# A change to a kernel

A Trainium2 kernel in raw Bass. Each change is traced through the code before it is run; then its result is given, and at the end why.

## The inputs

From the reference program:

~~~python
kernel_name = 'mk_flamingo_gated_d1_seqx_r2_90e205'
~~~

The reference program's inputs, by name, type and shape:

~~~text
x: float32 [4, 1024, 512]
ctx_1024: float32 [4, 1024, 512]
mask_Bx1xSxS2_ik1: int32 [4, 1, 1024, 1024]
g_xattn: float32 [1]
g_ffn: float32 [1]
L0_xattn_adj: float32 [1024, 1024]
L0_xattn_Wq: float32 [512, 512]
L0_xattn_bq: float32 [512]
L0_xattn_Wk: float32 [512, 512]
L0_xattn_bk: float32 [512]
L0_xattn_Wv: float32 [512, 512]
L0_xattn_bv: float32 [512]
L0_xattn_Wo: float32 [512, 512]
L0_xattn_bo: float32 [512]
L0_ffn_cn_w1: float32 [512, 512]
L0_ffn_cn_b1: float32 [512]
L0_ffn_cn_w2: float32 [512, 256]
L0_ffn_cn_b2: float32 [256]
L0_ffn_cn_w3: float32 [256, 128]
L0_ffn_cn_b3: float32 [128]
L0_ffn_cn_w4: float32 [128, 1]
L0_ffn_cn_b4: float32 [1]
L0_ffn_gc_w1: float32 [512, 256]
L0_ffn_gc_b1: float32 [256]
L0_ffn_gc_w2: float32 [256, 128]
L0_ffn_gc_b2: float32 [128]
L0_ffn_gc_w3: float32 [128, 1]
L0_ffn_gc_b3: float32 [1]
L0_ffn_adaptive_range: float32 [1]
~~~

## The kernel

This version passes the check below. Parts that the changes do not touch are left out, as marked.

~~~python
from contextlib import ExitStack
from dataclasses import dataclass
from typing import Any
import numpy as np
import concourse.bass as bass
from concourse import mybir
P = 128
F32 = mybir.dt.float32
F32R = mybir.dt.float32r
I32 = mybir.dt.int32
ALU = mybir.AluOpType
ACT = mybir.ActivationFunctionType
B, S, E, H = 4, 1024, 512, 16
D = E // H
TOK = B * S
ET = E // P
HPG = P // D
CH = 512
NCH = TOK // CH
TT = CH // P
# ... lines 21 to 23 left out
QB = 256
# ... lines 25 to 31 left out
SB_K0 = SB_V0 + 4096
# ... lines 33 to 35 left out
SB_ST = SB_WO + 16384
SB_REST = SB_ST + 8192
SB_SMALL = SB_END - 1536
ds = bass.ds
def wait(eng, sem, value):
    if isinstance(value, int) and value <= 0:
        return
    eng.wait_ge(sem, value)
# ... lines 44 to 49 left out
        self.nc, self.offset, self.end = nc, offset, end
    def __call__(self, name, shape, dt=F32):
        size = 4 * int(np.prod(shape[1:]))
        at, self.offset = self.offset, self.offset + (size + 31) // 32 * 32
        assert self.offset <= self.end, (name, self.offset, self.end)
        return self.nc.alloc_sbuf_tensor_at(name, shape, dt, offset=at)
# ... lines 56 to 116 left out
    for part, tile in enumerate((w.hi, w.lo)):
# ... lines 118 to 123 left out
def three_pass(pe, acc, w_hi, w_lo, r_hi, r_lo, first, last):
    pe.matmul(acc, w_hi, r_hi, start=first, stop=False)
    pe.matmul(acc, w_lo, r_hi, start=False, stop=False)
    return pe.matmul(acc, w_hi, r_lo, start=False, stop=last)
def project_phase(nc, x, ctxT, WqT, bq, WkT, bk, WvT, bv, adj, mask, q_parts, k_parts, v_all, ident, am, k_first, q_first, v_first, stored, v_stored, small, g_xattn, g_ffn):
    with ExitStack() as ctx:
        low, outputs = Placer(nc, SB_Q1, SB_REST), Placer(nc, SB_REST, SB_REST + 24576)
        sb = Placer(nc, SB_REST + 24576, SB_SMALL)
        def sem(name):
            return ctx.enter_context(nc.semaphore(name))
# ... lines 134 to 154 left out
        acc = ctx.enter_context(nc.psum_tensor("p_acc", [P, 4, CH], F32))
        x_t = ctx.enter_context(nc.psum_tensor("p_x_t", [P, ET, CH], F32))
        w_loaded = [sem(f"p_w_loaded{n}") for n in range(3)]
# ... lines 158 to 261 left out
        def _(pe):
# ... lines 263 to 271 left out
            def chunk(c, first):
                cs = (c_hi, c_lo)
                xs = (xT_hi, xT_lo)
                for m in range(4):
                    w = lambda part, t: (w_hi, w_lo)[part][:, 0, t, m * P:(m + 1) * P]
                    product(c, m, w, lambda part, t: cs[part][:, t, :]).then_inc(acc_ready, 1)
# ... lines 278 to 286 left out
                for m in range(4):
                    w = lambda part, t: cs[part][:, t, m * P:(m + 1) * P]
                    product(c, 4 + m, w, lambda part, t: (w_hi, w_lo)[part][:, 1, t, :]).then_inc(acc_ready, 1)
# ... lines 290 to 293 left out
                for m in range(4):
                    w = lambda part, t: (w_hi, w_lo)[part][:, 2, t, m * P:(m + 1) * P]
                    product(c, 8 + m, w, lambda part, t: xs[part][:, t, :]).then_inc(acc_ready, 1)
# ... lines 297 to 300 left out
        def _(act):
            for t in range(ET):
                act.dma_start(w_raw[0][:, t, :], WkT[t * P:(t + 1) * P, :]).then_inc(wk_tile_loaded[t], 16)
            for t in range(ET):
                act.wait_ge(c_tile_loaded[t], 16)
                act.activation(c_hi[:, t, :], c_raw[:, t, :], ACT.Copy).then_inc(c_hi_ready, 1)
                act.wait_ge(wk_tile_loaded[t], 16)
                act.activation(w_hi[:, 0, t, :], w_raw[0][:, t, :], ACT.Copy).then_inc(w_hi_ready, 1)
            def split_context(c):
                act.wait_ge(c_loaded, 16 * c)
                wait(act, acc_ready, NACC * c - 4)
                act.activation(c_hi[:], c_raw[:], ACT.Copy).then_inc(c_hi_ready, ET)
            def split_weight(n):
                act.wait_ge(w_loaded[n], 16)
                act.activation(w_hi[:, n], w_raw[n][:], ACT.Copy, scale=INV_SQRT_D if n == 2 else 1.0).then_inc(w_hi_ready, ET)
# ... lines 316 to 319 left out
            def high_parts(c, n0, bias):
                for m in range(4):
                    wait(act, stored[m], 64 * c + (32 if n0 else 0))
                    act.wait_ge(acc_ready, NACC * c + n0 + m + 1)
                    act.activation(out_hi[:, m, :], acc[:, (n0 + m) % 4, :], ACT.Identity,
                                   bias=bias[:, m:m + 1]).then_inc(hi_ready, 1)
            def chunk(c, more):
                high_parts(c, 0, bias_k)
                for t in range(ET):
                    act.wait_ge(xT_ready, 4 * c + t + 1)
                    act.activation(xT_hi[:, t, :], x_t[:, t, :], ACT.Copy).then_inc(xT_hi_ready, 1)
# ... lines 331 to 341 left out
        def _(dve):
# ... lines 343 to 352 left out
            def norm_apply(c):
                dve.wait_ge(rstd_ready, c + 1)
                wait(dve, xT_ready, 4 * c)
# ... lines 356 to 359 left out
            def split_context(c):
                dve.wait_ge(c_hi_ready, ET * (c + 1))
                dve.tensor_tensor(c_lo[:], c_raw[:], c_hi[:].bitcast(F32), ALU.subtract).then_inc(c_lo_ready, ET)
            def split_weight(n):
                dve.wait_ge(w_hi_ready, ET * (n + 1))
                dve.scalar_tensor_tensor(w_lo[:, n], w_raw[n][:], INV_SQRT_D if n == 2 else 1.0, w_hi[:, n].bitcast(F32),
                                         ALU.mult, ALU.subtract).then_inc(w_lo_ready, ET)
            for t in range(ET):
                dve.wait_ge(c_hi_ready, t + 1)
                dve.tensor_tensor(c_lo[:, t, :], c_raw[:, t, :], c_hi[:, t, :].bitcast(F32), ALU.subtract).then_inc(c_lo_ready, 1)
                dve.wait_ge(w_hi_ready, t + 1)
                dve.tensor_tensor(w_lo[:, 0, t, :], w_raw[0][:, t, :], w_hi[:, 0, t, :].bitcast(F32), ALU.subtract).then_inc(w_lo_ready, 1)
# ... lines 372 to 378 left out
            def low_parts(c, n0, h0, bias):
                for m in range(4):
                    wait(dve, stored[m], 64 * c + (32 if n0 else 0))
                    dve.wait_ge(hi_ready, 8 * c + h0 + m + 1)
                    dve.scalar_tensor_tensor(out_lo[:, m, :], acc[:, (n0 + m) % 4, :], bias[:, m:m + 1],
                                             out_hi[:, m, :].bitcast(F32), ALU.add, ALU.subtract).then_inc(acc_read, 1)
            def chunk(c, more):
                low_parts(c, 0, 0, bias_k)
                for t in range(ET):
                    dve.wait_ge(xT_hi_ready, 4 * c + t + 1)
                    dve.tensor_tensor(xT_lo[:, t, :], x_t[:, t, :], xT_hi[:, t, :].bitcast(F32), ALU.subtract).then_inc(xT_lo_ready, 1)
                wait(dve, v_stored, 16 * c)
                for m in range(4):
                    dve.wait_ge(acc_ready, NACC * c + 4 + m + 1)
                    dve.tensor_tensor(v_out[:, m, :], acc[:, m, :], bv_rows[:], ALU.add).then_inc(acc_read, 1)
# ... lines 394 to 402 left out
def attention_phase(nc, x, adj, mask, small, small_arrays, bo, WoT, cn_w1, q_parts, k_parts, v_all, ident, am, k_first, q_first, v_first, stored, v_stored,
# ... lines 404 to 419 left out
    with ExitStack() as ctx:
        def sem(name):
            return ctx.enter_context(nc.semaphore(name))
# ... lines 423 to 429 left out
        sb = Placer(nc, SB_REST, SB_SMALL)
# ... lines 431 to 472 left out
        o_stored, rinv_stored = weighted.o_stored, weighted.rinv_stored
# ... lines 474 to 482 left out
        def parts(p, r):
# ... lines 484 to 499 left out
        def _(sp):
# ... lines 501 to 504 left out
            def load_small():
                b1, b2, b3, b4, w4, gb1, gb2, gb3, gw3, adaptive_range = small_arrays
                with nc.allow_non_contiguous_dma(reason="a bias of one element per partition"):
# ... lines 508 to 511 left out
                    sp.dma_start(small.w4_col[:], w4).then_inc(small_loaded, 16)
                    sp.dma_start(small.gw3_col[:], gw3).then_inc(small_loaded, 16)
            def load_v(G):
                b, g = G // GPB, G % GPB
                wait(sp, pv_ready, NQB * (G - 1))
# ... lines 517 to 519 left out
            def store_o(n):
                b, g, qb = n // BPB, n // NQB % GPB, n % NQB
                sp.wait_ge(o_ready, n + 2)
                sp.dma_start(weighted.o_all[g * P:(g + 1) * P, b * S + qb * QB:b * S + (qb + 1) * QB], o_sb[:, n % 2]).then_inc(o_stored[n % 2], 16)
            def store_rinv(G):
                sp.wait_ge(rinvT_ready, G + 1)
                sp.dma_start(weighted.rinv_all[G], rinvT[:]).then_inc(rinv_stored, 16)
            def load_masks(b, t):
                n = KT * (b - 1) + t
                wait(sp, am_built, n - 1)
                sp.dma_start(m_raw[:, t % 2, :], mask[b * S + t * P:b * S + (t + 1) * P, :]).then_inc(m_loaded[t % 2], 16)
# ... lines 531 to 533 left out
            def load_x(c):
                wait(sp, x_bo_stored, 16 * c)
                wait(sp, weighted.stored, 32 * sum(weighted_at(n) is not None for n in range(X_SLOTS[c])))
# ... lines 537 to 540 left out
            def load_wo():
                sp.wait_ge(weighted.stored, 32 * WO_BEHIND)
                sp.dma_start(wo_raw[:], WoT.rearrange("(t p) f -> p t f", p=P)).then_inc(wo_loaded, 16)
            load_x(0)
            for t in range(NG * NQB):
# ... lines 546 to 565 left out
                if t + 4 < SLOTS and weighted_at(t + 4) is not None:
                    n = weighted_at(t + 4)
                    wait(sp, x_bo_stored, 16 * sum(slot < t + 4 for slot in X_SLOTS))
# ... lines 569 to 580 left out
        def _(pool):
            pool.sem_inc(am_ready, BPB)
            def load_k(G):
                b, g = G // GPB, G % GPB
                wait(pool, sc_ready, UG * (G - 1))
                pool.wait_ge(stored[g], 128 * (b + 1))
                for quad, part in enumerate(K_STACK):
                    src = k_parts[part, g * P:(g + 1) * P, b * S:(b + 1) * S].rearrange("(h d) s -> d h s", d=D)
                    pool.dma_start(k_st[g % 2][quad * D:(quad + 1) * D], src).then_inc(k_loaded[g % 2], 16)
            def load_q(G, qb):
                b, g = G // GPB, G % GPB
                if G:
                    wait(pool, sc_ready, UG * (G - 1) + UB * (qb + 1))
                pool.wait_ge(stored[g], 128 * (b + 1))
                for quad, part in enumerate(Q_STACK):
                    src = q_parts[part, g * P:(g + 1) * P, b * S + qb * QB:b * S + (qb + 1) * QB].rearrange("(h d) s -> d h s", d=D)
                    pool.dma_start(q_st[qb][quad * D:(quad + 1) * D], src).then_inc(q_loaded[qb], 16)
# ... lines 598 to 607 left out
            def add_bias(c):
                if c == 0:
                    pool.wait_ge(bo_loaded, 16)
                    pool.tensor_tensor(gated_bo[:], gated_bo[:], small.gate_x[:].to_broadcast([P, E]), ALU.mult).then_inc(bo_ready, 1)
# ... lines 612 to 614 left out
            def prepare_small():
# ... lines 616 to 618 left out
                pool.tensor_scalar(small.range_7[:], small.range_3[:], 0.7, 0.0, ALU.mult, ALU.add).then_inc(small_halved, 1)
# ... lines 620 to 623 left out
            def split_wo():
# ... lines 625 to 628 left out
                pool.tensor_tensor(wo_d[:], wo_t[:], wo_raw[:], ALU.subtract).then_inc(wo_step, 1)
                pool.wait_ge(wo_step, 2)
                pool.tensor_tensor(wo_hi[:], wo_t[:], wo_d[:], ALU.subtract).then_inc(wo_step, 1)
                pool.wait_ge(wo_step, 3)
                pool.tensor_tensor(wo_lo[:], wo_raw[:], wo_hi[:].bitcast(F32), ALU.subtract).then_inc(wo_step, 1)
            def load_first_attention():
                pool.wait_ge(sc_ready, UG * (NG - 1))
                pool.wait_ge(weighted.stored, 32 * 2 * GPB)
                for j, tiles in enumerate(zip(X_hi, X_lo)):
                    if j == 1:
                        pool.wait_ge(neg_ready, UG * (NG - 1) + 2 * UB)
                    for part, tile in enumerate(tiles):
                        src = weighted.parts[part, :, j * CH:(j + 1) * CH].rearrange("(t p) s -> p t s", p=P)
                        pool.dma_start(tile[:], src).then_inc(X_loaded[j], 16)
# ... lines 643 to 674 left out
        def _(pe):
            pe.sem_inc(rinvT_ps_ready, 1)
            def scores(p, r):
# ... lines 678 to 681 left out
                if r % UG == 0:
                    wait(pe, k_loaded[par], 48 * (p + par))
                if r % UB == 0:
                    wait(pe, q_loaded[qb], 48 * (2 * p + par + (qb > 0)))
                wait(pe, neg_ready, u - 1)
# ... lines 687 to 691 left out
            def transposes(p, r, half):
# ... lines 693 to 695 left out
                wait(pe, tr_read[half], u)
# ... lines 697 to 700 left out
            def weighted_values(p, r):
                u, blk, _ = parts(p, r)
# ... lines 703 to 709 left out
                if t == 0:
                    wait(pe, o_ready, blk - 1)
                    if prev % NQB == 0:
                        wait(pe, v_loaded[vpar], 16 * (p + vpar))
                    if r == UB or r == UB + UG:
                        wait(pe, rinvT_ready, 2 * p + r // UG)
# ... lines 716 to 720 left out
            def transpose_rinv(G, first):
                if first:
# ... lines 723 to 744 left out
        def _(act):
            def read_transposes(p, r):
                if not exists(p, r):
                    return
                u, _, _ = parts(p, r)
                h, qt = r % UB // 2, r % 2
                act.wait_ge(tr_ready[0], u + 1)
                if r % UB == 0:
                    wait(act, pv_ready, (PAIR // UB) * p + r // UB - 1)
                act.activation(probT[:, (r // UB) % 2, h, 0:4, qt * P:(qt + 1) * P],
                               tr_ps[:, 0, :].rearrange("p (t q) -> p t q", t=4), ACT.Copy).then_inc(tr_read[0], 1)
            act.sem_inc(o_ready, 1)
            def read_output(blk, par, first):
                if first:
# ... lines 759 to 761 left out
                act.activation(o_sb[:, par, :], o_ps[:, par, 0:QB], ACT.Copy).then_inc(o_ready, 1)
            def step(p, r):
                u, blk, _ = parts(p, r)
# ... lines 765 to 767 left out
                for half in range(2):
                    wait(act, tr_ready[half], u - NPROB + 1)
                act.activation(prob[:, r % NPROB, :], neg[:, r % 2, :], ACT.Exp, scale=-1.0, bias=row_min[:, r % 2:r % 2 + 1],
# ... lines 771 to 780 left out
        def _(dve):
            dve.memset(rinv[:], 1.0).then_inc(rinv_filled, 1)
            dve.wait_ge(rinv_filled, 1)
            def read_transposes(p, r):
                if not exists(p, r):
                    return
                u, _, _ = parts(p, r)
                h, qt = r % UB // 2, r % 2
                if r % UB == 0:
                    wait(dve, pv_ready, (PAIR // UB) * p + r // UB - 1)
# ... lines 791 to 793 left out
            def inverse_sums(G, par, first):
                if first:
                    return
                dve.wait_ge(prob_ready, UG * G)
                wait(dve, rinvT_ps_ready, G)
                dve.reciprocal(rinv[:, 0:UG], row_sum[:, par, :]).then_inc(rinv_ready, 1)
            def read_rinv(G, first):
                if first:
# ... lines 802 to 805 left out
            def step(p, r):
                u, blk, G = parts(p, r)
                qb, qt = (r // UB) % NQB, r % 2
                first = isinstance(p, int) and p == 0
                if r % UB == 0:
                    dve.wait_ge(am_ready, blk + 1)
                wait(dve, prob_ready, u - 1)
# ... lines 813 to 817 left out
                if r % UG == 3:
                    inverse_sums(G, 1 - r // UG, first and r < UG)
                if r % UG == 7:
                    read_rinv(G, first and r < UG)
            run(dve, step)
            for k in range(DVE_LAG, 0, -1):
                read_transposes(NPAIR - 1, PAIR - k)
            inverse_sums(NG, 1, False)
            read_rinv(NG, False)
def ffn_phase(nc, weighted, x_bo, x_bo_stored, small, ident, wo_hi, wo_lo, w1_raw, w1_loaded, X_hi, X_lo, X_loaded, x1, x_loaded,
              cn_w2, cn_w3, gc_w1, gc_w2, out):
# ... lines 829 to 834 stand in the diff
    with ExitStack() as ctx:
        low, staged, sb = Placer(nc, SB_V0, SB_K0), Placer(nc, SB_ST, SB_REST), Placer(nc, SB_REST, SB_SMALL)
        def ps(name, shape):
            return ctx.enter_context(nc.psum_tensor(name, shape, F32))
        def sem(name):
            return ctx.enter_context(nc.semaphore(name))
# ... lines 841 to 847 stand in the diff
            return isinstance(b, int) and b == 0
        def x_before(b):
            return x1 if at_start(b) else x_rows
        w2 = low("f_w2", [P, ET, F2])
# ... lines 852 to 858 stand in the diff
        coef = sb("f_coef", [P, NJ, CH])
        alpha = sb("f_alpha", [P, NJ, CH])
        beta = sb("f_beta", [P, NJ, CH])
        pair_raw = alpha
        cross = sb("f_cross", [P, CH])
        stats = sb("f_stats", [P, TT, 6])
# ... lines 865 to 881 left out
        acc = ps("f_acc", [P, 4, CH])
        tr = ps("f_tr", [P, 2, CH])
        z4 = ps("f_z4", [P, NJ, CH])
        w_loaded = sem("f_w_loaded")
# ... lines 886 to 892 left out
        x1_ready = sem("f_x1_ready")
# ... lines 894 to 906 left out
        product_ready = sem("f_product_ready")
        own_read = sem("f_own_read")
        shared_read = sem("f_shared_read")
# ... lines 910 to 913 left out
        g2_ready = sem("f_g2_ready")
        gz3_ready = sem("f_gz3_ready")
        g3_ready = sem("f_g3_ready")
        base_ready = sem("f_base_ready")
        mul_ready = sem("f_mul_ready")
# ... lines 919 to 924 stand in the diff
        h3_ready = sem("f_h3_ready")
        z4_ready = sem("f_z4_ready")
        t_ready = sem("f_t_ready")
        coef_step = sem("f_coef_step")
        cols_ps_ready = sem("f_cols_ps_ready")
# ... lines 930 to 932 left out
        twist_ready = sem("f_twist_ready")
        y_base = sem("f_y_base")
        y_ready = sem("f_y_ready")
        block = ctx.enter_context(nc.Block())
        def xT_bank(place):
# ... lines 938 to 943 stand in the diff
        def batches(eng, body):
            for b in range(B):
                body(b, b == 0, b < B - 1)
        def rows(array, b, j):
            return array[ds(b * S + j * CH, CH), :].rearrange("(t p) e -> p t e", p=P)
        @block.sync
        def _(sp):
# ... lines 951 to 957 left out
            for tile, array in ((w2, cn_w2), (w3, cn_w3)):
                sp.dma_start(tile[:], array.rearrange("(t p) f -> p t f", p=P)).then_inc(w_loaded, 16)
            def batch(b, first, more):
                wait(sp, z4_ready, NJ * CYCLES * b)
                sp.dma_start(gw1, gc_w1.rearrange("(t p) f -> p t f", p=P)).then_inc(gw_loaded, 16)
                sp.dma_start(gw2, gc_w2.rearrange("(t p) f -> p t f", p=P)).then_inc(gw_loaded, 16)
                if first:
                    for n in range(LATE, 2 * B * GPB):
                        load_weighted(sp, weighted, n)
                        store_weighted(sp, weighted, n)
                    sp.wait_ge(weighted.stored, 32 * 2 * B * GPB)
                else:
# ... lines 970 to 977 stand in the diff
            for s in range(TT):
                sp.wait_ge(y_ready, TT * (NJ * B - 1) + s + 1)
                sp.dma_start(rows(out, B - 1, NJ - 1)[:, s], u[NJ - 1][:, s]).then_inc(y_stored[NJ - 1], 16)
            sp.wait_ge(y_stored[0], 16 * B)
# ... lines 982 to 993 stand in the diff
            pool.tensor_tensor(A[0][:, 0:2, :], A[1][:, 2:4, :], A[1][:, 0:2, :], ALU.subtract).then_inc(w1_sums_ready, 1)
            pool.tensor_tensor(A[0][:, 2:4, :], A[1][:, 0:2, :], A[1][:, 2:4, :], ALU.add).then_inc(w1_sums_ready, 1)
            def split_pair(b, j, pair):
                k = NJ * b + j
                pool.wait_ge(pair_ready, 2 * k + pair + 1)
                pool.wait_ge(pair_hi_ready, 2 * k + pair + 1)
                pool.tensor_tensor(pair_lo[:, pair, :], pair_raw[:, pair, :], pair_hi[:, pair, :].bitcast(F32), ALU.subtract).then_inc(pair_lo_ready, 1)
# ... lines 1001 to 1006 left out
            def batch(b, first, more):
                inverse_std(b, 0)
                split_pair(b, 0, 0)
                split_pair(b, 0, 1)
                inverse_std(b, 1)
                split_pair(b, 1, 0)
                split_pair(b, 1, 1)
                if first:
# ... lines 1015 to 1022 stand in the diff
            def project(b, j, s):
                k = NJ * TT * b + TT * j + s
                if j > 0:
                    pe.wait_ge(x1_ready, k - TT + 1)
                for t in range(ET):
                    if s == 0 and t == 0:
                        pe.wait_ge(X_loaded[j], 32 * (b + 1))
                    last = three_pass(pe, acc[:, s, :], X_hi[j][:, t, s * P:(s + 1) * P], X_lo[j][:, t, s * P:(s + 1) * P],
                                      wo_hi[:, t, :], wo_lo[:, t, :], t == 0, t == ET - 1)
                last.then_inc(o_ready, 1)
            def transpose_x(b, j, pair):
                if pair == 0:
                    pe.wait_ge(xn_ready, NJ * b + j + 1)
                for place in (2 * pair, 2 * pair + 1):
                    t = ORDER[place]
                    wait(pe, xT_lo_ready, ET * (NJ * b + j) + place + 1 - ET)
# ... lines 1039 to 1041 left out
            def first_layer(b, j, m):
                k = NJ * b + j
                n = ET * k + m
                cs = slice(m * P, (m + 1) * P)
                X, pair = (X_hi[j], X_lo[j]), (pair_hi, pair_lo)
                for bank, terms in enumerate((((X, 0, 4), (X, 1, 5)), ((X, 2, 2), (X, 3, 3)), ((pair, 0, 0),), ((pair, 1, 1),))):
                    if j == 0 and m == 0:
                        pe.wait_ge(x1_ready, NJ * TT * b + TT + bank + 1)
                    elif bank < 2:
# ... lines 1051 to 1053 left out
                    for i, (source, t, w) in enumerate(terms):
                        if m == 0 and bank < 2:
                            pe.wait_ge(xT_lo_ready, ET * k + ORDER.index(t) + 1)
                        elif m == 0:
                            pe.wait_ge(pair_lo_ready, 2 * k + t + 1)
                        last = three_pass(pe, acc[:, bank, :], w1_hi[:, w, cs], w1_lo[:, w, cs], source[0][:, t, :], source[1][:, t, :],
                                          i == 0, i == len(terms) - 1)
                    last.then_inc(product_ready, 1)
# ... lines 1062 to 1073 left out
            def global_layer3(b):
                pe.wait_ge(g2_ready, b + 1)
                pe.matmul(z4[:, 1, 3:4], small.gw3[:], g2[:], start=True, stop=True).then_inc(gz3_ready, 1)
            def layer2(b, n, j, tiles):
                k = turn(b, n, j)
                if n == 0 and 0 in tiles:
                    if j == 0:
                        pe.wait_ge(own_read, 2 * ET * NJ * (b + 1))
# ... lines 1082 to 1087 stand in the diff
                        if t == ET - 1:
                            last.then_inc(z2_ready, 1)
            def layer3(b, n, j):
                k = turn(b, n, j)
                for t in range(2):
                    pe.wait_ge(h2_ready, 2 * k + t + 1)
                    last = pe.matmul(tr[:, j, :], w3[:, t, :], h2[j][:, t, :], start=t == 0, stop=t == 1)
                last.then_inc(z3_ready, 1)
            def layer4(b, n, j):
                k = turn(b, n, j)
# ... lines 1098 to 1100 left out
                pe.matmul(z4[:, j, :], small.w4[:], h2[j][:, 0, :], start=True, stop=True).then_inc(z4_ready, 1)
            def layer4_columns(b, j):
                k = turn(b, CYCLES - 1, j)
                pe.wait_ge(h3_ready, k + 1)
                for s in range(TT):
                    last = pe.matmul(tr[:, j, s:s + 1], h2[j][:, 0, s * P:(s + 1) * P], small.w4_col[:], start=True, stop=True)
# ... lines 1107 to 1112 left out
            def batch(b, first, more):
# ... lines 1114 to 1118 left out
                wait(pe, y_cols_step, 6 * NJ * b)
# ... lines 1120 to 1122 left out
                if first:
# ... lines 1124 to 1131 left out
                if first:
                    pe.wait_ge(w_loaded, 32)
# ... lines 1134 to 1156 left out
        def _(act):
            act.wait_ge(w1_loaded, 16)
            act.activation(w1_hi[:, 0:2], A[1][:, 0:2], ACT.Copy).then_inc(w1_hi_ready, 1)
            act.wait_ge(w1_sums_ready, 2)
            act.activation(w1_hi[:, 2:4], A[0][:, 0:2], ACT.Copy).then_inc(w1_hi_ready, 1)
            act.activation(w1_hi[:, 4], A[0][:, 2], ACT.Copy, scale=-1.0).then_inc(w1_hi_ready, 1)
            act.activation(w1_hi[:, 5], A[0][:, 3], ACT.Copy).then_inc(w1_hi_ready, 1)
            def normalise(b, j):
                act.wait_ge(shift_ready, NJ * b + j + 1)
                for s in range(TT):
                    last = act.activation(xn[j][:, s, :], x1[j][:, s, :], ACT.Identity, scale=rstd[:, s:s + 1], bias=shift[:, s:s + 1])
                last.then_inc(xn_ready, 1)
            def split_x(b, j, pair):
                for place in (2 * pair, 2 * pair + 1):
                    t = ORDER[place]
                    act.wait_ge(xT_ready, ET * (NJ * b + j) + place + 1)
                    act.activation(X_hi[j][:, t, :], xT_bank(place), ACT.Copy, accum_out=sums[:, j, t:t + 1]).then_inc(xT_hi_ready, 1)
                    if place == 2 * pair:
                        if j:
                            act.wait_ge(pair_lo_ready, 2 * (NJ * b + j))
                        act.activation(pair_raw[:, pair, :], xT_bank(place), ACT.Copy).then_inc(pair_copied, 1)
            def split_pair(b, j, pair):
                k = NJ * b + j
                if pair == 0:
                    wait(act, product_ready, 4 * ET * k)
                act.wait_ge(pair_ready, 2 * k + pair + 1)
                act.activation(pair_hi[:, pair, :], pair_raw[:, pair, :], ACT.Copy).then_inc(pair_hi_ready, 1)
            def read_own(b, j, m):
                n = ET * (NJ * b + j) + m
                for bank, target in enumerate((Bt, A)):
                    act.wait_ge(product_ready, 4 * n + bank + 1)
                    act.activation(target[j][:, m, :], acc[:, bank, :], ACT.Copy).then_inc(own_read, 1)
            def first_cycle_h1(b, j, m):
# ... lines 1190 to 1199 stand in the diff
                act.activation(h2[j][:, m, :], acc[:, 2 * j + m, :], ACT.Gelu, bias=small.b2[:, m:m + 1]).then_inc(h2_ready, 1)
            def h3_all(b, n, j):
                act.wait_ge(z3_ready, turn(b, n, j) + 1)
                act.activation(h2[j][:, 0, :], tr[:, j, :], ACT.Gelu, bias=small.b3[:]).then_inc(h3_ready, 1)
            def gate(b, n, j):
                act.wait_ge(z4_ready, turn(b, n, j) + 1)
                act.activation(coef[:, j, :], z4[:, j, :], ACT.Tanh, scale=0.5, bias=small.half_b4[:]).then_inc(t_ready, 1)
            def gate_columns(b, j):
                act.wait_ge(z4_ready, turn(b, CYCLES - 1, j) + 1)
                act.activation(t_cols[:, j, :], tr[:, j, 0:TT], ACT.Tanh, scale=0.5, bias=small.half_b4[:]).then_inc(t_ready, 1)
            def pack(b, j):
                h = P // 2
                act.wait_ge(coef_step, coef_steps(b, 1, j))
                act.activation(coef[0:h, j, :], alpha[0:h, j, :], ACT.Copy)
                act.activation(coef[h:P, j, :], beta[h:P, j, :], ACT.Copy).then_inc(packed, 1)
            def twist(b, j, s):
                act.wait_ge(y_cols_step, 6 * (NJ * b + j) + 6)
                for t in range(ET):
                    source, kind = ((2, 1), (3, 2), (0, 2), (1, 1))[t]
                    last = act.activation(Bt[j][:, s, t * P:(t + 1) * P], xn[j][:, s, source * P:(source + 1) * P], ACT.Copy, scale=y_cols[:, j, kind, s:s + 1])
                last.then_inc(twist_ready, 1)
            def batch(b, first, more):
# ... lines 1222 to 1236 left out
                split_pair(b, 1, 0)
                split_pair(b, 1, 1)
                read_own(b, 1, 0)
                first_cycle_h1(b, 0, 3)
                act.wait_ge(gz1_ready, b + 1)
# ... lines 1242 to 1247 stand in the diff
                first_cycle_h1(b, 1, 1)
                read_own(b, 1, 3)
                act.wait_ge(gz2_ready, b + 1)
                act.activation(g2[:], z4[:, 1, 2:3], ACT.Gelu, bias=small.gb2[:]).then_inc(g2_ready, 1)
                first_cycle_h1(b, 1, 2)
                act.wait_ge(gz3_ready, b + 1)
                act.activation(g_tanh[:], z4[:, 1, 3:4], ACT.Tanh, scale=0.5, bias=small.half_gb3[:]).then_inc(g3_ready, 1)
# ... lines 1255 to 1279 left out
        def _(dve):
            def prepare_weights():
                dve.wait_ge(w1_loaded, 16)
                w, w_sums = A[1], A[0]
                dve.wait_ge(w1_hi_ready, 1)
                dve.tensor_tensor(w1_lo[:, 0:2], w[:, 0:2], w1_hi[:, 0:2].bitcast(F32), ALU.subtract).then_inc(w1_lo_ready, 1)
                dve.wait_ge(w1_hi_ready, 4)
                dve.tensor_tensor(w1_lo[:, 2:4], w_sums[:, 0:2], w1_hi[:, 2:4].bitcast(F32), ALU.subtract)
                dve.scalar_tensor_tensor(w1_lo[:, 4], w_sums[:, 2], -1.0, w1_hi[:, 4].bitcast(F32), ALU.mult, ALU.subtract)
                dve.tensor_tensor(w1_lo[:, 5], w_sums[:, 3], w1_hi[:, 5].bitcast(F32), ALU.subtract).then_inc(w1_lo_ready, 1)
            def residual(b, j, s):
# ... lines 1291 to 1294 left out
                dve.scalar_tensor_tensor(x1[j][:, s, :], acc[:, s, :], small.gate_x[:], x_before(b)[j][:, s, :], ALU.mult, ALU.add).then_inc(x1_ready, 1)
                dve.wait_ge(x1_ready, k + 1)
# ... lines 1297 to 1308 left out
            def split_x(b, j, pair):
                k = NJ * b + j
                for place in (2 * pair, 2 * pair + 1):
# ... lines 1312 to 1317 left out
                    dve.tensor_tensor(X_lo[j][:, t, :], xT_bank(place), X_hi[j][:, t, :].bitcast(F32), ALU.subtract).then_inc(xT_lo_ready, 1)
            def add_shared(b, j, m):
                n = ET * (NJ * b + j) + m
                for step, (target, op) in enumerate(((Bt, ALU.add), (A, ALU.add), (Bt, ALU.subtract), (A, ALU.add))):
                    if step < 2:
                        dve.wait_ge(own_read, 2 * n + step + 1)
                    else:
# ... lines 1325 to 1330 stand in the diff
                dve.wait_ge(t_ready, turn(b, n, j) + 1)
                if n == 0:
                    if j == 0:
                        dve.wait_ge(base_ready, b + 1)
                    dve.tensor_scalar(be, c, small.range_3[:], base[:], ALU.mult, ALU.add).then_inc(coef_step, 1)
                    return
                dve.tensor_scalar(c, c, small.range_3[:], base[:], ALU.mult, ALU.add).then_inc(coef_step, 1)
# ... lines 1338 to 1342 left out
            def mix(b, n, j):
                k = ET * (((CYCLES - 1) * b + n - 1) * NJ + j)
                dve.wait_ge(coef_step, coef_steps(b, n - 1, j))
                def multiply(m):
                    if n == 1:
                        dve.tensor_tensor(u[j][:, m, :], Bt[j][:, m, :], beta[:, j, :], ALU.mult).then_inc(mul_ready, 1)
                    else:
                        dve.tensor_tensor(u[j][:, m, :], A[j][:, m, :], alpha[:, j, :], ALU.mult).then_inc(mul_ready, 1)
                        dve.tensor_tensor(Bt[j][:, m, :], Bt[j][:, m, :], beta[:, j, :], ALU.mult).then_inc(B_scaled, 1)
                def add(m):
# ... lines 1353 to 1355 left out
                    other = A if n == 1 else Bt
# ... lines 1357 to 1362 left out
            def gated_columns(b, j):
                k = NJ * b + j
                dve.wait_ge(cols_ps_ready, k + 1)
                dve.tensor_scalar(cols[:, j].rearrange("p k s -> p s k"), z4[:, j, 0:2 * TT].rearrange("p (s k) -> p s k", k=2),
                                  small.gate_f[:], None, ALU.mult).then_inc(cols_ready, 1)
            def y_columns(b, j):
# ... lines 1369 to 1371 left out
                dve.wait_ge(t_ready, turn(b, CYCLES - 1, j) + 1)
                dve.tensor_scalar(c, t_cols[:, j], small.range_3[:], base[:], ALU.mult, ALU.add).then_inc(y_cols_step, 1)
# ... lines 1374 to 1378 left out
                dve.tensor_tensor(y_cols[:, j, 0], al, cross_be, ALU.subtract).then_inc(y_cols_step, 1)
                dve.wait_ge(y_cols_step, done + 3)
                dve.tensor_tensor(y_cols[:, j, 1], be, cross_al, ALU.add).then_inc(y_cols_step, 1)
                dve.scalar_tensor_tensor(y_cols[:, j, 2], cross_al, -1.0, be, ALU.mult, ALU.subtract).then_inc(y_cols_step, 1)
# ... lines 1383 to 1385 left out
            def finish(b, j, s):
# ... lines 1387 to 1389 left out
                for t in range(ET):
                    source, kind = ((2, 1), (3, 2), (0, 2), (1, 1))[t]
                    last = dve.scalar_tensor_tensor(u[j][:, s, t * P:(t + 1) * P], xn[j][:, s, source * P:(source + 1) * P], y_cols[:, j, kind, s:s + 1],
# ... lines 1393 to 1398 left out
            def batch(b, first, more):
                def finish_before(s):
                    if not first:
# ... lines 1402 to 1409 left out
                if first:
# ... lines 1411 to 1421 left out
                add_shared(b, 0, 1)
                split_x(b, 1, 0)
                add_shared(b, 0, 2)
                split_x(b, 1, 1)
                dve.wait_ge(xT_hi_ready, NJ * ET * (b + 1))
# ... lines 1427 to 1435 stand in the diff
                    n, j = k // NJ, k % NJ
# ... lines 1437 to 1442 stand in the diff
                        if j == 0:
                            for s in range(TT):
                                finish(b, 0, s)
            batches(dve, batch)
            finish(B - 1, 1, 0)
# ... lines 1448 to 1454 left out
def gated_block(nc, x, ctxT, mask, adj, WqT, bq, WkT, bk, WvT, g_xattn, g_ffn, bv, WoT, bo, cn_w1, cn_b1, cn_w2, cn_b2, cn_w3, cn_b3,
# ... lines 1456 to 1462 left out
    rinv_all = scratch("rinv_all", (B * H // HPG, HPG * S // P, P))
    att_parts = scratch("att_parts", (2, E, TOK))
    x_bo = scratch("x_bo", (TOK, E))
    def at(offset, name, shape, dt=F32):
        return nc.alloc_sbuf_tensor_at(name, shape, dt, offset=offset)
    ident = at(SB_FIRST, "ident", [P, P])
    am = at(SB_AM, "am", [P, S // P, S])
    v_first = at(SB_V0, "v_first", [P, S // P, P])
    k_first = at(SB_K0, "k_first", [P, HPG, S], F32R)
    q_first = at(SB_Q0, "q_first", [P, HPG, QB], F32R)
    X0_hi, X0_lo = at(SB_K0, "X0_hi", [P, ET, CH], F32R), at(SB_K0 + 8192, "X0_lo", [P, ET, CH], F32R)
    X1_hi, X1_lo = at(SB_AM, "X1_hi", [P, ET, CH], F32R), at(SB_AM + 8192, "X1_lo", [P, ET, CH], F32R)
    x1 = [at(SB_AM + 16384 + 8192 * j, f"x1_{j}", [P, TT, E]) for j in range(2)]
    X_hi, X_lo = [X0_hi, X1_hi], [X0_lo, X1_lo]
# ... lines 1477 to 1479 left out
    st = [at(SB_ST + 2048 * n, f"st_{name}", [P, CH]) for n, name in enumerate(("o", "rinv", "hi", "lo"))]
    place = Placer(nc, SB_SMALL, SB_END)
    columns = dict(gate_x=1, gate_f=1, b1=ET, b2=2, b3=1, gb1=2, gb2=1, half_b4=1, half_gb3=1, range_3=1, range_7=1, w4_col=1, gw3_col=1, w4=P, gw3=P)
    small = Small(**{name: place(f"small_{name}", [P, width]) for name, width in columns.items()})
    with ExitStack() as ctx:
        def sem(name):
            return ctx.enter_context(nc.semaphore(name))
# ... lines 1487 to 1490 left out
        X_loaded = [sem(f"X{j}_loaded") for j in range(2)]
        x_loaded = [sem(f"x{j}_loaded") for j in range(2)]
        weighted = Weighted(*st, o_all, rinv_all, att_parts, [sem(f"o_stored{n}") for n in range(2)], sem("rinv_stored"),
                            sem("weighted_loaded"), sem("weighted_step"), sem("weighted_stored"))
        project_phase(nc, x, ctxT, WqT, bq, WkT, bk, WvT, bv, adj, mask, q_parts, k_parts, v_all, ident, am, k_first, q_first, v_first,
                      stored, v_stored, small, g_xattn, g_ffn)
        attention_phase(nc, x, adj, mask, small, (cn_b1, cn_b2, cn_b3, cn_b4, cn_w4, gc_b1, gc_b2, gc_b3, gc_w3, adaptive_range), bo, WoT, cn_w1, q_parts, k_parts, v_all, ident, am, k_first, q_first, v_first,
                        stored, v_stored, weighted, x_bo, st_rows, x_bo_stored, wo_hi, wo_lo, w1_raw, w1_loaded, X_hi, X_lo, X_loaded, x1, x_loaded)
        ffn_phase(nc, weighted, x_bo, x_bo_stored, small, ident, wo_hi, wo_lo, w1_raw, w1_loaded, X_hi, X_lo, X_loaded, x1, x_loaded,
                  cn_w2, cn_w3, gc_w1, gc_w2, out)
def kernel(x, ctx_1024, mask_Bx1xSxS2_ik1, g_xattn, g_ffn, L0_xattn_adj, L0_xattn_Wq, L0_xattn_bq, L0_xattn_Wk, L0_xattn_bk,
# ... lines 1502 to 1504 left out
    arrays = dict(
        x=x.reshape(TOK, E), mask=mask_Bx1xSxS2_ik1.reshape(TOK, S), adj=L0_xattn_adj,
# ... lines 1507 to 1517 left out
    return result.results[0]["out"].reshape(B, S, E)
~~~

## The check

Each version is built for the chip and then run in the instruction-level simulator with its race detector on. The run must end, and the outputs must be finite and agree with the reference within bounds. A version can fail by a data race, a semaphore race, a deadlock, NaN or inf, wrong values, a read of memory that it has not written, or a refusal by the build. The simulator fills memory that was never written with NaN and refuses most reads of bytes that still belong to an earlier tile.

## Change 1, to the kernel above

~~~diff
--- before.py
+++ after.py
@@ -829,6 +829,7 @@
     NJ = S // CH
     F2, F3 = E // 2, E // 4
     CYCLES = 3
+    SPLIT = 1
     GPB = H // HPG
     LATE = 2 * (B * GPB - 2)
     ORDER = (0, 2, 1, 3)
@@ -841,7 +842,11 @@
         w1_hi = sb("f_w1_hi", [P, 6, E], F32R)
         w1_lo = sb("f_w1_lo", [P, 6, E], F32R)
         w3 = sb("f_w3", [P, 2, F3])
+        u_hi_at = [sb.offset, SB_K0]
         x_rows = [staged("f_x_rows0", [P, TT, E]), sb("f_x_rows1", [P, TT, E])]
+        u_hi = [nc.alloc_sbuf_tensor_at(f"f_u_hi{j}", [P, ET, CH], F32R, offset=u_hi_at[j]) for j in range(NJ)]
+        w2_hi = nc.alloc_sbuf_tensor_at("f_w2_hi", [P, ET, F2], F32R, offset=SB_K0 + 8192)
+        w2_lo = nc.alloc_sbuf_tensor_at("f_w2_lo", [P, ET, F2], F32R, offset=SB_K0 + 12288)
         pair_hi = sb("f_pair_hi", [P, 2, CH], F32R)
         pair_lo = sb("f_pair_lo", [P, 2, CH], F32R)
         def at_start(b):
@@ -852,7 +857,9 @@
         xn = [sb(f"f_xn{j}", [P, TT, E]) for j in range(NJ)]
         A = [sb("f_A0", [P, ET, CH]), w1_raw]
         Bt = [sb(f"f_B{j}", [P, ET, CH]) for j in range(NJ)]
+        u_at = [sb.offset + 4 * ET * CH * j for j in range(NJ)]
         u = [sb(f"f_u{j}", [P, ET, CH]) for j in range(NJ)]
+        u_lo = [nc.alloc_sbuf_tensor_at(f"f_u_lo{j}", [P, ET, CH], F32R, offset=u_at[j]) for j in range(NJ)]
         h2 = [sb(f"f_h2_{j}", [P, 2, CH]) for j in range(NJ)]
         gw1 = h2[0][:].rearrange("p m (t f) -> p (m t) f", f=F2)
         gw2 = h2[1][:, 0, 0:2 * F3].rearrange("p (t f) -> p t f", f=F3)
@@ -919,6 +926,9 @@
         B_scaled = sem("f_B_scaled")
         u_ready = sem("f_u_ready")
         h1_ready = sem("f_h1_ready")
+        u_lo_ready = sem("f_u_lo_ready")
+        w2_hi_ready = sem("f_w2_hi_ready")
+        w2_lo_ready = sem("f_w2_lo_ready")
         z2_ready = sem("f_z2_ready")
         h2_ready = sem("f_h2_ready")
         z3_ready = sem("f_z3_ready")
@@ -938,6 +948,8 @@
             return (tr, z4)[place // 2][:, place % 2, :]
         def turn(b, n, j):
             return (CYCLES * b + n) * NJ + j
+        def turn_split(b, n, j):
+            return (SPLIT * b + n) * NJ + j
         def coef_steps(b, n, j):
             per_cycle = (1, 4)
             return NJ * sum(per_cycle) * b + NJ * sum(per_cycle[:n]) + per_cycle[n] * (j + 1)
@@ -970,8 +982,10 @@
                     store_y(b - 1, 1)
                 if more:
                     for j in range(NJ):
-                        if not first:
-                            sp.wait_ge(x1_ready, TT * (NJ * b + j + 1))
+                        if j == 1:
+                            sp.wait_ge(z2_ready, 2 * turn(b, SPLIT - 1, 0) + 2)
+                        elif not first:
+                            sp.wait_ge(x1_ready, TT * (NJ * b + 1))
                         load_x(b + 1, j)
                 store_y(b, 0)
             batches(sp, batch)
@@ -982,12 +996,14 @@
             sp.wait_ge(y_stored[1], 16 * (B - 1 + TT))
         @block.gpsimd
         def _(pool):
-            def load_attention(b, j):
-                wait(pool, product_ready, 4 * ET * (NJ * (b - 1) + j + 1) if b else 0)
+            def load_attention(b, j, part):
+                if j == 0:
+                    pool.wait_ge(z2_ready, 2 * turn(b - 1, SPLIT - 1, 1) + 2)
+                else:
+                    pool.wait_ge(product_ready, 4 * ET * (NJ * (b - 1) + j + 1))
                 pool.wait_ge(weighted.stored, 32 * 2 * GPB * (b + 1))
-                for part, tile in enumerate((X_hi[j], X_lo[j])):
-                    src = weighted.parts[part, :, b * S + j * CH:b * S + (j + 1) * CH].rearrange("(t p) s -> p t s", p=P)
-                    pool.dma_start(tile[:], src).then_inc(X_loaded[j], 16)
+                src = weighted.parts[part, :, b * S + j * CH:b * S + (j + 1) * CH].rearrange("(t p) s -> p t s", p=P)
+                pool.dma_start((X_hi, X_lo)[part][j][:], src).then_inc(X_loaded[j], 16)
             pool.memset(minus_half[:], -0.5).then_inc(filled, 1)
             pool.wait_ge(filled, 1)
             pool.wait_ge(w1_loaded, 16)
@@ -1015,8 +1031,9 @@
                     for n in range(LATE, 2 * B * GPB):
                         split_weighted(pool, weighted, n)
                 if more:
-                    load_attention(b + 1, 0)
-                    load_attention(b + 1, 1)
+                    for j in (1, 0):
+                        for part in range(2):
+                            load_attention(b + 1, j, part)
             batches(pool, batch)
         @block.tensor
         def _(pe):
@@ -1082,6 +1099,16 @@
                     else:
                         pe.wait_ge(shared_read, 4 * ET * NJ * (b + 1))
                 for t in tiles:
+                    if n < SPLIT:
+                        pe.wait_ge(w2_lo_ready, b + 1)
+                        pe.wait_ge(u_lo_ready, ET * turn_split(b, n, j) + t + 1)
+                        for m in range(2):
+                            ms = slice(m * P, (m + 1) * P)
+                            last = three_pass(pe, acc[:, 2 * j + m, :], w2_hi[:, t, ms], w2_lo[:, t, ms], u_hi[j][:, t, :], u_lo[j][:, t, :],
+                                              t == 0, t == ET - 1)
+                            if t == ET - 1:
+                                last.then_inc(z2_ready, 1)
+                        continue
                     pe.wait_ge(h1_ready, ET * k + t + 1)
                     for m in range(2):
                         last = pe.matmul(acc[:, 2 * j + m, :], w2[:, t, m * P:(m + 1) * P], u[j][:, t, :], start=t == 0, stop=t == ET - 1)
@@ -1190,10 +1217,18 @@
                 if m == 0:
                     wait(act, y_stored[j], 16 * b)
                 act.wait_ge(shared_read, 4 * (ET * (NJ * b + j) + m) + 4)
+                act.activation(u_hi[j][:, m, :], A[j][:, m, :], ACT.Gelu, bias=small.b1[:, m:m + 1])
                 act.activation(u[j][:, m, :], A[j][:, m, :], ACT.Gelu, bias=small.b1[:, m:m + 1]).then_inc(h1_ready, 1)
+            def split_w2(b):
+                act.wait_ge(product_ready, 4 * ET * (NJ * b + 1))
+                if b == 0:
+                    act.wait_ge(w_loaded, 32)
+                act.activation(w2_hi[:], w2[:], ACT.Copy).then_inc(w2_hi_ready, 1)
             def h1(b, n, j, m):
                 k = ((CYCLES - 1) * b + n - 1) * NJ + j
                 act.wait_ge(u_ready, ET * k + m + 1)
+                if n < SPLIT:
+                    act.activation(u_hi[j][:, m, :], u[j][:, m, :], ACT.Gelu, bias=small.b1[:, m:m + 1])
                 act.activation(u[j][:, m, :], u[j][:, m, :], ACT.Gelu, bias=small.b1[:, m:m + 1]).then_inc(h1_ready, 1)
             def h2_half(b, n, j, m):
                 act.wait_ge(z2_ready, 2 * turn(b, n, j) + m + 1)
@@ -1242,6 +1277,7 @@
                 for m in range(2):
                     last = act.activation(g1[:, m:m + 1], z4[:, 1, m:m + 1], ACT.Gelu, scale=1.0 / S, bias=small.gb1[:, m:m + 1])
                 last.then_inc(g1_ready, 1)
+                split_w2(b)
                 read_own(b, 1, 1)
                 first_cycle_h1(b, 1, 0)
                 read_own(b, 1, 2)
@@ -1325,6 +1361,13 @@
                         dve.wait_ge(shared_read, 4 * n + step - 1)
                     dve.wait_ge(product_ready, 4 * n + 3 + step // 2)
                     dve.tensor_tensor(target[j][:, m, :], target[j][:, m, :], acc[:, 2 + step // 2, :], op).then_inc(shared_read, 1)
+            def split_w2(b):
+                dve.wait_ge(w2_hi_ready, b + 1)
+                dve.tensor_tensor(w2_lo[:], w2[:], w2_hi[:].bitcast(F32), ALU.subtract).then_inc(w2_lo_ready, 1)
+            def split_u(b, n, j):
+                for m in range(ET):
+                    dve.wait_ge(h1_ready, ET * turn(b, n, j) + m + 1)
+                    dve.tensor_tensor(u_lo[j][:, m, :], u[j][:, m, :], u_hi[j][:, m, :].bitcast(F32), ALU.subtract).then_inc(u_lo_ready, 1)
             def coefficients(b, n, j):
                 al, be, c = alpha[:, j, :], beta[:, j, :], coef[:, j, :]
                 done = coef_steps(b, n, j) - (1, 4)[n]
@@ -1427,9 +1470,12 @@
                 dve.tensor_tensor(total[:], sums[:, 0, :], sums[:, 1, :], ALU.add).then_inc(total_ready, 1)
                 add_shared(b, 0, 3)
                 add_shared(b, 1, 0)
+                split_w2(b)
                 add_shared(b, 1, 1)
                 add_shared(b, 1, 2)
+                split_u(b, 0, 0)
                 add_shared(b, 1, 3)
+                split_u(b, 0, 1)
                 dve.wait_ge(g3_ready, b + 1)
                 dve.tensor_scalar(base[:], g_tanh[:], small.range_7[:], BASE_COUPLING, ALU.mult, ALU.add).then_inc(base_ready, 1)
                 for k in range(NJ * CYCLES):
@@ -1437,6 +1483,8 @@
                     if n < CYCLES - 1:
                         coefficients(b, n, j)
                         mix(b, n + 1, j)
+                        if n + 1 < SPLIT:
+                            split_u(b, n + 1, j)
                     else:
                         gated_columns(b, j)
                         y_columns(b, j)
~~~

### Trace

1. The hunks, in order.
 - `SPLIT = 1`.
 - `u_hi[0]` is placed at the offset where `x_rows[1]` is allocated next; `u_hi[1]` at `SB_K0` (the bytes of `X0_hi`); `w2_hi` and `w2_lo` at `SB_K0 + 8192` and `+ 12288` (`X0_lo`).
 - `u_lo[j]` lies on `u[j]`.
 - Three new semaphores: `u_lo_ready`, `w2_hi_ready`, `w2_lo_ready`; a helper `turn_split`.
 - SP: the load of `x_rows[1]` waits on `z2_ready`.
 - Pool: `load_attention` goes by part, j = 1 first, and j = 0 waits on `z2_ready`.
 - PE: layer 2 at n = 0 becomes `three_pass`.
 - ACT: `u_hi` is written in `first_cycle_h1`; `split_w2`.
 - DVE: `split_w2` and `split_u` are called between and after the `add_shared` calls.

2. Sizes. `u_hi` is 4·512·4 = 8192 bytes per partition, as is `x_rows[1]` ([P, 4, 512]). `X0_hi` is 8192. `w2_hi` and `w2_lo` are 4·256·4 = 4096 each, together exactly `X0_lo`, ending at `SB_K0 + 16384`, the end of `k_first`. `u_at` is 8192·j past the offset taken just before `u` is allocated, so each `u_lo[j]` covers `u[j]`. `alloc_sbuf_tensor_at` already overlays `k_first` and `X0_hi`. No sb space is added.

3. Does writing `u_hi[0]` destroy rows still needed from `x_rows[1]`? The printed reader is `residual(b, 1, s)` through `x_before(b)` for b > 0. `first_layer(b, 0, 0)` waits `x1_ready` up to `NJ*TT*b + TT + bank + 1`, that is 8b+8 at bank 3, so all four residuals of j = 1 are done before the bank 3 product. `first_cycle_h1(b, 0, 0)` waits `shared_read` 4·(8b)+4, whose last step needs that product. ACT writes afterwards. At b = 0 the rows come from `x1`.

4. Can the next rows arrive on `u_hi[0]` too early? SP waits `2 * turn(b, SPLIT - 1, 0) + 2` = 12b+2. Layer 2 gives two increments per (n, j), 12 per batch, all from PE: at b = 0 the value is 2, at b = 2 it is 26, the second bank of (2, 0, 0). `h2_half` uses the same numbering. PE's reads of `u_hi[0]` are then finished, and DVE's came before `u_lo_ready`. The order is closed.

5. Does that SP wait block something layer 2 needs? `first_cycle_h1(b, j, 0)` waits `y_stored[j]` 16b. For j = 1 that store is `store_y(b - 1, 1)`, issued before the loads in batch b; for j = 0 it is `store_y(b - 1, 0)` at the end of batch b−1. The gw loads also precede. There is no cycle.

6. `X0_hi` and `X0_lo`. ACT's `split_w2` waits `product_ready` 4·4·(2b+1) = 16, 48, 80, 112: all `first_layer(b, 0, m)` complete, and they read `X_hi[0]` and `X_lo[0]`. `u_hi[1]` is written after `shared_read` of j = 1, m = 0, later still. The DVE writes of `X_lo[0]` preceded those matmuls. Pool reloads j = 0 only at `z2_ready` ≥ 12b+4 (4, 16, 28), the completion of `layer2(b, 0, 1)`, the last user of `u_hi[1]` and the split weights, since n ≥ 1 uses plain `w2`. j = 1 still waits 16·(2b+2), as before. Each j gets two DMAs of 16, matching `32 * (b + 1)`. Pool's loads stand after its batch work, so their later start starves nothing printed in batch b.

7. Who writes `w2_hi` and `w2_lo` before PE reads? ACT waits `w_loaded` 32 (two DMAs of 16, so the full count) at b = 0 and copies `w2`, then raises `w2_hi_ready`. DVE waits b+1, subtracts, raises `w2_lo_ready`; PE waits b+1. One increment per batch matches.

8. The first activation in `first_cycle_h1` has no increment. Could DVE read `u_hi` before it lands? The next ACT instruction writes `u` and raises `h1_ready`. The Trainium skill says the ScalarE queue is strict FIFO, which by itself speaks of order and not of visibility. Yet the printed `pack` signals two ACT writes through the second one's increment, and `normalise` signals four through the last, so the check accepts a later same-engine completion as covering earlier writes. The access closes on that evidence.

9. `u_lo` overwrites `u` in place. DVE reads element i of `u` and `u_hi` and writes element i of the same address, with identical patterns. Both operands start at partition 0, and output is F32R as for `X_lo`. After it, nobody needs unsplit `u` at n = 0: PE takes `u_hi` and `u_lo`. Both Gelus read `A`, not `u`, so neither sees the other's output; the in-place hazard would be only in `h1`, which runs for n ≥ 1, where `n < SPLIT` is false and the one activation stays as before.

10. Next writers of `u`: `mix(b, 1, j)` follows `coefficients(b, 0, j)`, which waits `t_ready`, behind `gate`, layers 4, 3 and 2 of the same j. PE's reads of `u_lo` are finished.

11. Counts of `u_lo_ready`: four per split, two splits per batch, eight per batch. `turn_split(b, 0, j)` = 2b+... must equal that: `(SPLIT*b + n)*NJ + j` = (b)·2 + j, times 4 is 8b + 4j. For b = 3, j = 1 the last wait is 32 = 4·8. DVE waits `h1_ready` at 4·turn(b, 0, j)+m+1 = 24b+4j+m+1, the numbering PE used.

12. Deadlock across the new DVE waits? `split_w2` stands after `add_shared(b, 1, 0)`; ACT reaches its part after `read_own(b, 1, 0)` and g1, whose DVE input `total` is earlier. ACT's next need, `first_cycle_h1(b, 1, 0)`, is served by the already finished add. `split_u(b, 0, 0)` needs h1 of j = 0, with m = 3 issued before g1. `split_u(b, 0, 1)` follows `add_shared(b, 1, 3)`, so h1(b, 1, 3) has its input; g2 and g3 need PE. PE's full order is left out, but layer 2 at j = 0 already waits for every `own_read`, which follows g1, and at j = 1 for every `shared_read`; the new splits add no need of `base` or the coefficients. No cycle appears.

13. Banks and values. `acc[:, 2*j + m]` is one bank per group, opened by `start` at t == 0 and closed at t = 3; the two groups of one j sit in different banks. The waits guarding banks 0–1 and 2–3 stand before the new branch. hi·hi, lo·hi and hi·lo sum to nearly the full product, as elsewhere in the kernel; operands are F32R throughout.

14. Weighed: no fault followed. The riskiest new access is the reload of `X0_hi` and `X0_lo` over `u_hi[1]` and the split weights, closed by `pool.wait_ge(z2_ready, 2 * turn(b - 1, SPLIT - 1, 1) + 2)`. The residual doubt is the unprinted PE and ACT order. The forecast is a pass.

Verdict before the run: it passes the check (chance of passing: 85 in 100).

### Result

The version passed the check. It also gave the right result on a Trainium2 chip.

## Why change 1 passed

A near version failed with a data race:

~~~text
RaceCondition: Single-core race (core 0)
WRITE(f_u_hi0_18560) without proper synchronization with prior op WRITE(st_o_64) that updates weighted_loaded to 2256, but this WRITE only waited on weighted_loaded >= 2240. The prior op is SDMA packets on HWDGE queue of SP (qSPDynamicHW) engines 0,1,2,3,4,5,6,7,8,9,10,11,12,13,14,15 (#519 on engine 0).
Prior Instruction I-18613 :  SP DMACopy wait:S[rinv_stored]>=256 out=[dt.float32@st_o_64_set:[[512, 128], [1, 512]]] in=[dt.float32@o_all_set+1051648:[[4096, 128], [1, 512]]] queue=qSPDynamicHW mode=Copy oob_is_err=True cce_op=AluOpType.bypass single_packet=False ant_dge_precooked=True  update:S[weighted_loaded]+=16
[cut]
~~~

From that version to this one:

~~~diff
--- before.py
+++ after.py
@@ -843,7 +843,7 @@
         w1_lo = sb("f_w1_lo", [P, 6, E], F32R)
         w3 = sb("f_w3", [P, 2, F3])
-        x_at = [staged.offset, sb.offset]
+        u_hi_at = [sb.offset, SB_K0]
         x_rows = [staged("f_x_rows0", [P, TT, E]), sb("f_x_rows1", [P, TT, E])]
-        u_hi = [nc.alloc_sbuf_tensor_at(f"f_u_hi{j}", [P, ET, CH], F32R, offset=x_at[j]) for j in range(NJ)]
+        u_hi = [nc.alloc_sbuf_tensor_at(f"f_u_hi{j}", [P, ET, CH], F32R, offset=u_hi_at[j]) for j in range(NJ)]
         w2_hi = nc.alloc_sbuf_tensor_at("f_w2_hi", [P, ET, F2], F32R, offset=SB_K0 + 8192)
         w2_lo = nc.alloc_sbuf_tensor_at("f_w2_lo", [P, ET, F2], F32R, offset=SB_K0 + 12288)
@@ -983,5 +983,8 @@
                 if more:
                     for j in range(NJ):
-                        sp.wait_ge(z2_ready, 2 * turn(b, SPLIT - 1, j) + 2)
+                        if j == 1:
+                            sp.wait_ge(z2_ready, 2 * turn(b, SPLIT - 1, 0) + 2)
+                        elif not first:
+                            sp.wait_ge(x1_ready, TT * (NJ * b + 1))
                         load_x(b + 1, j)
                 store_y(b, 0)
@@ -995,5 +998,5 @@
         def _(pool):
             def load_attention(b, j, part):
-                if j == 0 and part == 1:
+                if j == 0:
                     pool.wait_ge(z2_ready, 2 * turn(b - 1, SPLIT - 1, 1) + 2)
                 else:
@@ -1029,8 +1032,7 @@
                         split_weighted(pool, weighted, n)
                 if more:
-                    load_attention(b + 1, 0, 0)
-                    load_attention(b + 1, 1, 0)
-                    load_attention(b + 1, 1, 1)
-                    load_attention(b + 1, 0, 1)
+                    for j in (1, 0):
+                        for part in range(2):
+                            load_attention(b + 1, j, part)
             batches(pool, batch)
         @block.tensor
~~~

The easiest place to break was the storage given to `u_hi[0]`. ACT fills it in batch 0, while SP may still be running the late work, `for n in range(LATE, 2 * B * GPB)`, through the staging tiles at `SB_ST`. This version takes `u_hi_at = [sb.offset, SB_K0]`, so the buffer lies on `x_rows[1]`, which holds no rows in batch 0 until SP loads those of batch 1 (batch 0 takes its rows from `x1`). Its last readers and next load are ordered by `x1_ready` and by `sp.wait_ge(z2_ready, 2 * turn(b, SPLIT - 1, 0) + 2)`.

The near version used `x_at = [staged.offset, sb.offset]`, which put `u_hi[0]` on `x_rows[0]`, the 8192 bytes at `SB_ST` that begin with `st_o`. The message names that pair of tiles: `f_u_hi0` written with only `weighted_loaded` >= 2240 known, while I-18613's load of `st_o` reaches 2256. Its source offset 1051648 is 256·4096 + 3072, so batch 3, group 2, likely the first late item. The writing instruction is not numbered; it is likely the `u_hi` Gelu in `first_cycle_h1`, whose printed waits name no `weighted` semaphore. The rule comes from the code and the message.

Moving `u_hi[1]` onto `X0_hi` made `if j == 0:` necessary for both parts of Pool's reload. SP's first load of `x_rows[0]` follows `weighted.stored` 32·32 = 1024.

The trace in hindsight. The forecast was right. Step 3 decided the place the near version broke: it showed that `x_rows[1]` is free when `u_hi[0]` is written; steps 4 and 6 closed the reloads of the moved buffers. Recounted: 12b+2, 12b+4, 16·(2b+1), 8b+4j and the last wait of 32 all stand. The trace did not compare the staging bytes at `SB_ST`, which this version leaves to `x_rows[0]`. Step 12 rested partly on left-out PE lines, and step 8 on an idiom of the passing kernel; the pass in the simulator, together with the right result on the chip, settles both for this program.

To carry over. When a new buffer is laid over an older tile, list every engine still using those bytes in the first batch, late staging DMAs included, and find the wait that orders the first write after each.
